# A change to a kernel

A Trainium2 kernel in Tile. Each change is traced through the code before it is run; then its result is given, and at the end why.

## The inputs

From the reference program:

~~~python
kernel_name = 'mk_conv_preact_d4_conv_nchw256_f1c7cb'
~~~

The reference program's inputs, by name, type and shape:

~~~text
x: float32 [4, 256, 56, 56]
L0_conv_reduce_w: float32 [64, 256]
L0_conv_reduce_b: float32 [64]
L0_conv_span_w: float32 [784, 64]
L0_conv_span_b: float32 [784]
L1_conv_w1: float32 [256, 256, 3, 3]
L1_conv_g1: float32 [256]
L1_conv_b1: float32 [256]
L1_conv_rm1: float32 [256]
L1_conv_rv1: float32 [256]
L1_conv_w2: float32 [256, 256, 3, 3]
L1_conv_g2: float32 [256]
L1_conv_b2: float32 [256]
L1_conv_rm2: float32 [256]
L1_conv_rv2: float32 [256]
L2_conv_w1: float32 [64, 256]
L2_conv_bn1_gamma: float32 [64]
L2_conv_bn1_beta: float32 [64]
L2_conv_bn1_mean: float32 [64]
L2_conv_bn1_var: float32 [64]
L2_conv_w2: float32 [784, 64]
L2_conv_b2: float32 [784]
L2_conv_bn2_gamma: float32 [256]
L2_conv_bn2_beta: float32 [256]
L2_conv_bn2_mean: float32 [256]
L2_conv_bn2_var: float32 [256]
L3_conv_W: float32 [256, 256]
L3_conv_b: float32 [256]
~~~

## The kernel

This version passes the check below. Parts that the changes do not touch are left out, as marked.

~~~python
from contextlib import ExitStack
import numpy as np
import concourse.bass as bass
import concourse.tile as tile
from concourse import mybir
from concourse._compat import with_exitstack
from concourse.masks import make_identity
F32 = mybir.dt.float32
AF = mybir.ActivationFunctionType
ALU = mybir.AluOpType
PSUM = bass.MemoryType.PSUM
DRAM = bass.MemoryType.DRAM
P = 128
B, C, H, W = 4, 256, 56, 56
NB = C // P
# ... lines 16 to 18 left out
R = 64
G, GC = 16, 16
GB = P // GC
KK = 7
CR = 8
NCHUNK = H // CR
# ... lines 25 to 28 left out
Q = QY * QX
NTY, NTX = -(-H // TY), W // TX
NT = NTY * NTX
TP = TY * TX
# ... lines 33 to 35 left out
ZN = ZF + Q
PB = 3
# ... lines 38 to 41 left out
WT, WPOS = W // 4, 6
CV_ROWS = 20
C1_ROWS = [(0, 20), (20, 38), (38, 56)]
C2_ROWS = [(0, 16), (16, 36), (36, 56)]
ST_ROWS = 4
(L1_G1, L1_B1, L1_M1, L1_V1, L1_G2, L1_B2, L1_M2, L1_V2, L2_G, L2_B, L2_M, L2_V, L3_B) = range(13)
(L0_RB, L2_G1, L2_B1, L2_M1, L2_V1) = range(5)
def run(g):
    for _ in g:
        pass
# ... lines 52 to 71 left out
):
    nc = tc.nc
    const = ctx.enter_context(tc.tile_pool(name="const", bufs=1))
    small = ctx.enter_context(tc.tile_pool(name="small", bufs=3))
    dram = ctx.enter_context(tc.tile_pool(name="dram", bufs=1, space=DRAM))
    arena = ctx.enter_context(tc.tile_pool(name="arena", bufs=1))
    def new_block():
        return arena.tile([P, HW], F32, name="xs", bufs=3)
    def new_h():
        return arena.tile([P, NT * TP], F32, name="hp")
    xv = x.rearrange("b (cb p) h w -> b cb p (h w)", p=P)
    ov = out.rearrange("b (cb p) h w -> b cb p (h w)", p=P)
# ... lines 84 to 87 left out
    src = [[[xv[b, cb] for cb in range(NB)] for b in range(B)], stage(1), stage(2), stage(3)]
    z2_dram = dram.tile([P, G // 2, ZN], F32, name="z2_dram")
    zb2_dram = dram.tile([Q, G, TP], F32, name="zb2_dram")
# ... lines 91 to 140 left out
    norms = [[[norm_sb[:, i, b, k, :] for k in range(2)] for b in range(B)] for i in range(4)]
    def new_sums(n, pool, bufs=2):
        return pool.tile([P, n, 6], F32, name="st", bufs=bufs)
    def norm_steps(st, one_bank, layer, b, cb):
        rstd, shift = (t[:, cb : cb + 1] for t in norms[layer][b])
        mv = small.tile([P, 2], F32, name="mv")
        nc.vector.bn_aggr(mv, st)
        yield
        ps = one_bank()
        nc.tensor.matmul(ps[:, 0:1], gavg_sb, mv[:, 0:1], start=True, stop=True)
        yield
        gm = small.tile([P, 1], F32, name="gm")
        nc.vector.tensor_copy(gm, ps[:, 0:1])
        d = small.tile([P, 1], F32, name="d")
        nc.vector.tensor_sub(d, mv[:, 0:1], gm)
        nc.vector.tensor_mul(d, d, d)
        nc.vector.tensor_add(d, d, mv[:, 1:2])
        yield
        ps = one_bank()
        nc.tensor.matmul(ps[:, 0:1], gavg_sb, d, start=True, stop=True)
        yield
        rsqrt_eps(rstd, ps[:, 0:1], GN_EPS)
        yield
        nc.vector.scalar_tensor_tensor(shift, gm, -1.0, rstd, ALU.mult, ALU.mult)
        yield
# ... lines 166 to 175 left out
                    reason="program order",
                )
            last[i.engine] = i
    def field(t):
        return t[:, ZF : ZF + KK * QX].rearrange("p (y x) -> p y x", x=QX)[:, :, :KK]
    def load_block(dst, block, parts=1):
        n = NCHUNK // parts
# ... lines 183 to 189 stand in the diff
            work = es.enter_context(tc.tile_pool(name="iwork", bufs=2))
            banks = es.enter_context(tc.tile_pool(name="banks", bufs=4, space=PSUM))
            def two_banks():
                return banks.tile([P, 2, 512], F32, name="ps")
            def one_bank():
                return two_banks()[:, 0, :]
            def warm(n):
                ps = one_bank()
                for _ in range(n):
                    nc.tensor.matmul(ps[:, :P], ident_sb, ident_sb, start=True, stop=True)
            def load(b, cb, parts=1):
                xs_of[b, cb] = new_block()
                load_block(xs_of[b, cb], xin[b][cb], parts)
            for cb in range(NB):
                if (0, cb) not in xs_of:
                    load(0, cb, 3)
            red_sb = wpool.tile([P, NB, 2, R], F32, name="red_sb")
            for i in range(2):
                nc.scalar.dma_start(red_sb[:, :, i], red.rearrange("(cb p) r -> p cb r", p=P))
            z_sb = wpool.tile([P, G // 2, ZN], F32, name="z_sb")
            zb_sb = wpool.tile([Q, G, TP], F32, name="zb_sb")
            def make_tables(z_sb, zb_sb, span, sb, scratch, eng, copy):
                n = NB * KK * KK * GB
                taps = scratch[:, :n].rearrange("p (cb k g) -> p cb k g", cb=NB, g=GB)
                for i in range(2):
                    for cb in range(NB):
                        eng.dma_start(taps[i * R : (i + 1) * R, cb], span[cb * R : (cb + 1) * R])
                bias_g = scratch[:, n : n + KK * KK].rearrange("p (y x) -> p y x", y=KK)
                bias_f = scratch[:, n + KK * KK : n + KK * KK + ZN]
                for i in range(2):
                    eng.dma_start(
                        bias_g[i * R : i * R + G].rearrange("g y x -> g (y x)"),
                        sb.rearrange("(g i) k -> g i k", i=GC)[:, 0, :],
# ... lines 223 to 226 left out
                for i in range(2):
                    half = slice(i * R, (i + 1) * R)
# ... lines 229 to 236 left out
                for i in range(2):
                    half = slice(i * R, i * R + G)
                    copy(field(bias_f[half]), bias_g[half])
                pair = two_banks()
                for p in range(TP):
                    k, i = divmod(p, 2)
                    half = slice(i * R, i * R + G)
# ... lines 244 to 256 left out
            def sums(b, cb):
                st = new_sums(NCHUNK, work, 3)
# ... lines 259 to 262 left out
            sums_of = {}
            units = [(b, cb) for b in range(B) for cb in range(NB)]
            columns = [(b, cb, tx) for b, cb in units for tx in range(NTX)]
# ... lines 266 to 268 left out
            def next_strip():
# ... lines 270 to 272 left out
                rstd, shift = (t[:, cb : cb + 1] for t in norms[layer][b])
                st = strip_sb
# ... lines 275 to 290 left out
            def next_windows():
# ... lines 292 to 301 left out
                for j in range(1, TY):
# ... lines 303 to 305 left out
                    eng = nc.sync if layer == 2 or j == 1 else nc.gpsimd
                    eng.dma_start(xw[Q - cut : Q, at : at + n, :], xw[:cut, 1 : 1 + n, :])
            h_of = {}
            def bottleneck(b):
                rstd, shift = norms[layer][b]
# ... lines 311 to 367 left out
            def tap_matrices(b, cb, hooks):
                hp = h_of[b]
                kt = big.tile([Q, GB, TP // PB, NT, PB], F32, name="kt")
                for n in range(GB // 2 * TP // PB):
                    gp, pb = divmod(n, TP // PB)
# ... lines 373 to 385 left out
                    if n % 4 == 1:
                        for i in range(2):
                            for k in range(PB):
                                nc.scalar.activation(
# ... lines 390 to 392 left out
                                    bias=zb_sb[:, cb * GB + g0 + i, p0 + k : p0 + k + 1],
# ... lines 394 to 406 left out
            def apply(b, cb, kt, tx, xw):
                img = xs_of[b, cb].rearrange("p (h w) -> p h w", w=W)
                y0 = 0
                for ng, tys, nty, rows in O_PARTS:
                    pair = two_banks()
                    nb, m = len(tys), ng * GC
                    v = pair[:, :nb, : ng * nty * TP].rearrange("p i (e n) -> p i e n", e=ng)
# ... lines 414 to 426 left out
                    un = work.tile([P, 2, O_PARTS[0][3] // 2 * TX], F32, name="un")
                    un = un.rearrange("p i n -> p (i n)")[:, : rows * TX]
                    part = un.rearrange("p (i n) -> p i n", i=nb)
                    if layer == 0:
                        nc.scalar.mul(part, o[0], bn["par"][ng][:, 0:1])
                    else:
                        nc.scalar.activation(
                            part, o[0], AF.Identity, bias=bn["t4"][:, cb : cb + 1], scale=bn["s4"][ng][:, 0, cb : cb + 1]
                        )
                    for e in range(1, ng):
                        s = bn["par"][ng][:, e : e + 1] if layer == 0 else bn["s4"][ng][:, e, cb : cb + 1]
                        nc.vector.scalar_tensor_tensor(part, o[e], s, part, ALU.mult, ALU.add)
                    dst = img[:, y0 : y0 + rows, tx * TX : (tx + 1) * TX]
                    y0 += rows
                    u = un.rearrange("p (r x) -> p r x", x=TX)
                    if layer == 0:
                        nc.gpsimd.tensor_tensor(dst, u, dst, ALU.add)
                    else:
# ... lines 445 to 453 stand in the diff
                nc.gpsimd.memset(one, 1.0)
                m2_of = [wpool.tile([H, W], F32, name=f"m2_{cb}") for cb in range(NB)]
                half = wpool.tile([P, H], F32, name="half")
                nc.gpsimd.memset(half, 0.0)
                first_of, cf_of = {}, {}
            def gx_tile():
                return work.tile([P, CR * W], F32, name="gx", bufs=3)
            def dead(b, cb, at, n):
                if b < B - 1:
                    return xs_of[b, cb][:, at : at + n]
                if None not in xs_of:
                    xs_of[None] = new_block()
                return xs_of[None][:, at : at + n]
            def channel_mean(b, cb):
                xs = xs_of[b, cb]
                rstd, shift = norms[3][b]
                if cb == 0:
                    first_of[b] = small.tile([P, NB], F32, name="first")
                nc.vector.tensor_scalar(
                    first_of[b][:, cb : cb + 1],
                    xs[:, 0:1],
                    rstd[:, cb : cb + 1],
                    shift[:, cb : cb + 1],
                    ALU.mult,
                    ALU.add,
# ... lines 479 to 485 stand in the diff
                ps = one_bank()
                pair = two_banks()
                for j in range(4):
                    at = slice(32 * j, 32 * j + 32)
                    nc.tensor.matmul(ps[at, 0:1], by[1], one, start=True, stop=True)
                for j in range(NCHUNK):
                    at = slice(32 * (j % 4), 32 * (j % 4) + 32)
                    nc.tensor.matmul(
                        pair[at, j // 4, : CR * W], by[0], xs[:, j * CR * W : (j + 1) * CR * W], start=True, stop=True
                    )
                add = small.tile([P, 1], F32, name="add")
                nc.vector.tensor_copy(add, ps[:, 0:1])
# ... lines 498 to 506 stand in the diff
            def gate_factors(b):
                w3_sb = [dead(b, 1, 4 * CR * W + ci * C, C) for ci in range(NB)]
                for ci in range(NB):
                    nc.sync.dma_start(w3_sb[ci], w3[ci * P : (ci + 1) * P])
                cf = small.tile([P, NB], F32, name="cf")
                cf_of[b] = cf
                yield
                for co in range(NB):
                    ps = one_bank()
                    for ci in range(NB):
                        nc.tensor.matmul(
                            ps[:, 0:1],
                            w3_sb[ci][:, co * P : (co + 1) * P],
# ... lines 520 to 523 left out
                    nc.scalar.activation(
                        cf[:, co : co + 1], ps[:, 0:1], AF.Sigmoid, bias=cp[:, co, L3_B : L3_B + 1]
                    )
                yield
                ps = one_bank()
                for i in range(2):
                    at = slice(i * R, i * R + W)
                    for cb in range(NB):
                        nc.tensor.matmul(
                            ps[at, :H],
                            m2_of[cb],
                            cs_sb[:, i * H : (i + 1) * H],
                            start=(cb == 0),
                            stop=(cb == NB - 1),
                        )
                yield
                for i in range(2):
                    at = slice(i * R, i * R + W)
                    nc.vector.tensor_copy(half[at], ps[at, :H])
                yield
                ps = one_bank()
                nc.tensor.matmul(ps[:H, :W], half, cs2_sb, start=True, stop=True)
                scale = small.tile([P, NB], F32, name="gscale")
                bias = small.tile([P, NB], F32, name="gbias")
                nc.vector.tensor_mul(scale, cf, norms[3][b][0])
                nc.vector.tensor_scalar_add(scale, scale, 1.0)
# ... lines 550 to 556 stand in the diff
            sf_of, gate_of = {}, {}
            def gate_chunk(b, j, cb):
                rstd, shift = norms[3][b]
                at = slice(j * CR * W, (j + 1) * CR * W)
                if cb == 0:
                    sf_of[b] = work.tile([P, CR * W], F32, name="sfb", bufs=2)
                    nc.gpsimd.dma_start(sf_of[b], sf_dram[b][j : j + 1].to_broadcast([P, CR * W]))
                sf = sf_of[b]
                xs = gx_tile()
                nc.gpsimd.dma_start(xs, xout[b][cb][:, at])
                yield
                xn = work.tile([P, CR * W], F32, name="gn", bufs=1)
                nc.gpsimd.tensor_scalar(
                    xn, xs, rstd[:, cb : cb + 1], shift[:, cb : cb + 1], ALU.mult, ALU.add
                )
                scale, bias = (t[:, cb : cb + 1] for t in gate_of[b])
                nc.gpsimd.tensor_scalar(xs, xs, scale, bias, ALU.mult, ALU.add)
                nc.gpsimd.tensor_tensor(xn, xn, sf, ALU.mult)
# ... lines 575 to 582 stand in the diff
                    for r in range(CR):
                        y = j * CR + r
                        nc.tensor.matmul(
                            sf[:, r * W : (r + 1) * W],
                            half[:, y : y + 1].to_broadcast([P, P]),
                            cs2_sb,
                            start=True,
# ... lines 590 to 604 stand in the diff
                for n in at:
                    hooks.setdefault(n, []).append(step(g))
            def norm_of(layer, b, cb, st):
                return norm_steps(st, one_bank, layer, b, cb)
            hooks0 = {}
            if layer == 0:
                since = mark()
                scratch = new_block()
                warm(12)
                run(make_tables(z_sb, zb_sb, span, sb, scratch, nc.scalar, nc.scalar.copy))
                warm(8)
                for cb in range(NB):
                    run(sums(0, cb))
                    run(norm_of(0, 0, cb, sums_of[0, cb]))
                run(bottleneck(0))
# ... lines 620 to 628 stand in the diff
            def last_column(sums):
                return lambda: sums(NTX - 1)
            def load_step(b, cb):
                return lambda: load(b, cb)
            chunks, begun = [], [0, 0]
            def advance(i):
                def go():
                    if begun[i] < len(chunks):
                        next(chunks[begun[i]], None)
# ... lines 638 to 640 left out
            def tables2():
                scratch = room["rows"] = new_block()
# ... lines 643 to 646 left out
                yield from make_tables(z2, zb2, span2, sb2, scratch, nc.sync, nc.vector.tensor_copy)
                nc.sync.dma_start(z2_dram, z2)
                nc.sync.dma_start(zb2_dram, zb2)
            prev = None
            for u, (b, cb) in enumerate(units):
                hooks = hooks0 if u == 0 else {}
                if prev is not None:
# ... lines 654 to 663 stand in the diff
                if b + 1 < B:
                    n = 16 if layer == 0 else (26, 21)[cb]
                    hooks.setdefault(n, []).append(load_step(b + 1, cb))
                if layer == 0 and cb == 1 and b + 1 < B:
                    place(hooks, norm_of(0, b + 1, 0, sums_of[b + 1, 0]), (15, 19, 20, 24, 25, 26))
                if layer == 0 and b == B - 1:
                    if cb == 0:
                        g2 = tables2()
                    hooks.setdefault(16, []).append(step(g2) if cb == 0 else ahead[0])
                kt = tap_matrices(b, cb, hooks)
                early = [[] for _ in range(NTX)]
                late = [[] for _ in range(NTX)]
                if b + 1 < B:
                    if layer == 0:
                        g = sums(b + 1, cb)
                        if cb == 0:
                            for tx in range(NTX):
                                late[tx].append(step(g))
                        else:
                            late[0] += [step(g)] * 4
                            late[1] += [step(g)] * 4
                            def norm_last():
                                yield from norm_of(0, b + 1, 1, sums_of[b + 1, 1])
                            g = norm_last()
                            late[1].append(step(g))
                            late[2] += [step(g)] * 2
                            late[3] += [step(g)] * 3
                            g = bottleneck(b + 1)
                            late[3].append(step(g))
                            late[4] += [step(g)] * 3
                            late[5] += [step(g)] * 3
                    elif cb == 1:
                        g = bottleneck(b + 1)
                        late[0].append(step(g))
                        for tx in range(1, 6):
                            late[tx].append(step(g))
                        early[6].append(step(g))
                if layer == 2 and b > 0:
                    if cb == 0:
                        chunks.extend(gate_chunk(b - 1, j, c) for j in range(NCHUNK) for c in range(NB))
# ... lines 704 to 706 left out
                if layer == 0 and b == B - 1:
                    for tx in range(6) if cb == 0 else range(3):
                        late[tx].append(step(g2) if cb == 0 else ahead[1 + tx])
                last = u == len(units) - 1
                st = small.tile([P, NTX, 6], F32, name="st_last", bufs=1) if last else new_sums(NTX, work, 3)
                img = xs_of[b, cb].rearrange("p (h w) -> p h w", w=W)
                def column_sums(tx, st=st, img=img):
                    nc.vector.bn_stats(st[:, tx, :], img[:, :, tx * TX : (tx + 1) * TX])
# ... lines 715 to 721 left out
                        column_sums(tx - 1)
                    for f in late[tx]:
                        f()
                if layer == 0 or b + 1 < B:
                    (nc.gpsimd if layer == 0 else nc.sync).dma_start(xout[b][cb], xs_of[b, cb])
                prev = b, cb, st, column_sums
# ... lines 728 to 739 stand in the diff
    def load_rows(i, xin):
        y0, y1 = C1_ROWS[i % 3]
        lo, hi = max(0, y0 - 1), min(H, y1 + 1)
        n = (CV_ROWS + 2) * W
        for ci in range(NB):
            dst = room["rows"][:, ci * n : ci * n + (hi - lo) * W]
            nc.sync.dma_start(dst, xin[i // 3][ci][:, lo * W : hi * W])
    def raw_weights(ci, part, parts, eng):
        n = 9 * C // parts
        t = room["h" if ci == 0 else "v2"]
        w = wc1[ci * P : (ci + 1) * P].rearrange("c k n -> c (k n)")
        eng.dma_start(t[:, part * n : (part + 1) * n], w[:, part * n : (part + 1) * n])
    def begin_conv():
        room["v2"] = new_block()
        load_rows(0, src[1])
        raw_weights(1, 0, 1, nc.sync)
    def begin_weights(part):
        if part == 0:
            room["h"] = new_h()
        raw_weights(0, part, 3, nc.scalar)
    def conv_layer(xin, xout, st, ahead):
        with ExitStack() as es:
            wpool = es.enter_context(tc.tile_pool(name="cw", bufs=1))
            work = es.enter_context(tc.tile_pool(name="cwork", bufs=2))
            mm_ps = es.enter_context(tc.tile_pool(name="cmm_ps", bufs=8, space=PSUM))
            def one_bank():
                return mm_ps.tile([P, 512], F32, name="mm")
            tt, stt = nc.vector.tensor_tensor, nc.vector.scalar_tensor_tensor
            KS, K2 = (1, 2, 3, 4, 0, 5), (1, 2, 3)
            u1_sb = wpool.tile([P, NB, 3, WPOS, C], F32, name="u1_sb")
            ux_sb = wpool.tile([P, NB, len(K2), C], F32, name="ux_sb")
            u2_sb = wpool.tile([P, NB, 3, WPOS, C], F32, name="u2_sb")
            room["xr"] = new_block()
            NY, NX = NB * CV_ROWS * WT, CV_ROWS * W
            n_xr = [0]
            def new_xr():
                n_xr[0] += 1
                at = (n_xr[0] - 1) % 2 * NX
                return room["xr"][:, at : at + NX]
            last_y = wpool.tile([P, NY], F32, name="last_y")
            def y_tile(k):
                if k < 5:
                    return room["h"][:, k * NY : (k + 1) * NY]
                return room["xr"][:, 2 * NX : 2 * NX + NY] if k == 5 else last_y
# ... lines 784 to 795 stand in the diff
                    w = wc[ci * P : (ci + 1) * P].rearrange("c (y x) n -> c y x n", y=3)
                    nc.sync.dma_start(u[:, ci, :, 0, :], w[:, :, 0, :])
                    nc.sync.dma_start(u[:, ci, :, 5, :], w[:, :, 2, :])
                    us = [u[:, ci, :, k, :] for k in range(WPOS)]
                    if raw is None:
                        w1 = new_xr()[:, : 3 * C].rearrange("p (y n) -> p y n", y=3)
                        nc.scalar.dma_start(w1, w[:, :, 1, :])
                        ws.append((us[0], w1, us[5], *us[1:5]))
                    else:
                        r = raw[ci][:, : 9 * C].rearrange("p (y x n) -> p x y n", y=3, x=3)
                        ws.append((r[:, 0], r[:, 1], r[:, 2], *us[1:5]))
                yield
                for w0, w1, w2, u1, u2, u3, u4 in ws:
                    tt(u2, w0, w2, ALU.add)
                    tt(u1, u2, w1, ALU.add)
                    tt(u2, u2, w1, ALU.subtract)
                    yield
                for w0, w1, w2, u1, u2, u3, u4 in ws:
                    stt(u4, w2, 4.0, w0, ALU.mult, ALU.add)
                    stt(u3, w1, 2.0, u4, ALU.mult, ALU.add)
                    stt(u4, w1, -2.0, u4, ALU.mult, ALU.add)
                    yield
            def column_weights(ci, k0, k1):
                w0, w1, w2 = (u1_sb[:, ci, y, k0:k1, :] for y in range(3))
                x = ux_sb[:, ci, k0 - 1 : k1 - 1, :]
                s = new_v2()[:, : (k1 - k0) * C].rearrange("p (k n) -> p k n", n=C)
                tt(s, w0, w2, ALU.add)
                tt(x, s, w1, ALU.subtract)
                tt(w1, s, w1, ALU.add)
            ph1 = wpool.tile([P, 4, CV_ROWS + 2, NB, WT + 1], F32, name="ph1")
            nc.gpsimd.memset(ph1[:, 0, :, :, 0:1], 0.0)
            nc.gpsimd.memset(ph1[:, 1, :, :, WT : WT + 1], 0.0)
            ph2 = wpool.tile([P, 4, H + 2, NB, WT + 1], F32, name="ph2")
# ... lines 829 to 841 left out
            v_of, v2_of, xr_of = {}, {}, {}
# ... lines 843 to 845 left out
            def load_residual(i, co):
                y0, y1 = C2_ROWS[i % 3]
                xr = new_xr()
                xr_of[i, co] = xr
                nc.sync.dma_start(xr[:, : (y1 - y0) * W], xin[i // 3][co][:, y0 * W : y1 * W])
            def phases(i):
                y0, y1, lo, hi = rows1(i)
                n, r0 = y1 - y0 + 2, lo - (y0 - 1)
                rstd, shift = norms[1][i // 3]
# ... lines 855 to 858 left out
                for ci in range(NB):
                    at = ci * (CV_ROWS + 2) * W
                    xr = room["rows"][:, at : at + (hi - lo) * W].rearrange("p (r t j) -> p j r t", t=WT, j=4)
# ... lines 862 to 867 left out
            def transform(v, ph, n):
                by = [ph[:, j].rearrange("p r c t -> p (r c) t") for j in range(4)]
                d = [t[:, :, :WT] for t in by] + [t[:, :, 1:] for t in by[:2]]
                vs = [v[:, k, : n * NB] for k in range(WPOS)]
                stt(vs[4], d[2], -4.0, d[4], ALU.mult, ALU.add)
                yield
                stt(vs[3], d[1], -4.0, d[3], ALU.mult, ALU.add)
                yield
                tt(vs[1], vs[4], vs[3], ALU.add)
                yield
                tt(vs[2], vs[4], vs[3], ALU.subtract)
                yield
                tt(vs[3], d[4], d[2], ALU.subtract)
                yield
                tt(vs[4], d[3], d[1], ALU.subtract)
                yield
                tt(vs[0], d[0], d[2], ALU.subtract)
                yield
                stt(vs[0], vs[3], 0.25, vs[0], ALU.mult, ALU.add)
                yield
                tt(vs[5], d[5], d[3], ALU.subtract)
                yield
                stt(vs[5], vs[4], -4.0, vs[5], ALU.mult, ALU.add)
                yield
                stt(vs[3], vs[4], 2.0, vs[3], ALU.mult, ALU.add)
                yield
                stt(vs[4], vs[4], -4.0, vs[3], ALU.mult, ALU.add)
                yield
            def new_v(key):
                v_of[key] = work.tile([P, WPOS, (CV_ROWS + 2) * NB, WT], F32, name="v")
                return v_of[key]
            def input1(i):
                y0, y1, _, _ = rows1(i)
                n = y1 - y0 + 2
                yield from transform(new_v((1, i)), ph1[:, :, :n], n)
# ... lines 903 to 918 stand in the diff
            def conv1(i, after, tail):
                y0, y1, _, _ = rows1(i)
                n = y1 - y0
                m = n // 2 * WT
                y_of = {}
                def y(name):
                    if name not in y_of:
                        t = {1: 0, 2: 1, 3: 2, "a": 3, "ya": 4, "yd": 5, "b": 6}[name]
                        y_of[name] = y_tile(t)[:, : NB * n * WT]
                    return y_of[name]
# ... lines 929 to 935 stand in the diff
                        for v2, e, u in ((va, 0, u1), (va, 1, ux), (vb, 0, u0), (vb, 1, u2)):
                            ps = one_bank()
                            banks.append(ps[:, : NB * m])
                            for co in range(NB):
                                for ci in range(NB):
                                    nc.tensor.matmul(
                                        ps[:, co * m : (co + 1) * m],
                                        u[ci][:, co * P : (co + 1) * P],
                                        v2[:, e, : n // 2, ci * WT : (ci + 1) * WT],
# ... lines 945 to 950 stand in the diff
                        o = y(k).rearrange("p (r e t) -> p e r t", e=2, t=WT)
                        rows_of = lambda t: t.rearrange("p (r t) -> p r t", t=WT)
                        tt(o[:, 0], rows_of(h), rows_of(m2), ALU.add)
                        tt(h, h, m2, ALU.subtract)
# ... lines 955 to 962 stand in the diff
                    else:
                        for co in range(NB):
                            ps = one_bank()[:, : n * WT]
                            j = 0
                            for ci in range(NB):
                                for dy in range(3):
                                    nc.tensor.matmul(
                                        ps,
                                        u1_sb[:, ci, dy, k, co * P : (co + 1) * P],
# ... lines 972 to 976 left out
                            at = slice(co * n * WT, (co + 1) * n * WT)
# ... lines 978 to 980 left out
                            elif k == 2:
                                tt(a, q, ps, ALU.add)
                                tt(q, ps, q, ALU.subtract)
                            elif k == 3:
                                nc.scalar.copy(t, ps)
                            elif k == 4:
                                tt(b, t, ps, ALU.add)
                                tt(t, t, ps, ALU.subtract)
                            elif k == 0:
                                stt(ya, a, -1.0 / 6, ps, ALU.mult, ALU.add)
                            else:
                                stt(yd, q, 1.0 / 6, ps, ALU.mult, ALU.add)
                            run_all(after[2 * s + co])
                        if k == 0:
                            stt(y("ya"), y("b"), 1.0 / 24, y("ya"), ALU.mult, ALU.add)
# ... lines 996 to 1000 left out
                def outputs(*js):
                    for j in js:
# ... lines 1003 to 1005 left out
                        for co in range(NB):
                            nc.scalar.activation(
# ... lines 1008 to 1010 left out
                                bias=bn["t1"][:, co : co + 1],
                                scale=s1[:, co : co + 1],
                            )
                tail += [lambda: outputs(0, 2), lambda: outputs(3, 1)]
            def conv2(i, after, sums, tail):
# ... lines 1016 to 1019 left out
                rstd, shift2 = norms[1][bb][0], shift_of[bb]
# ... lines 1021 to 1026 left out
                for co in range(NB):
# ... lines 1028 to 1087 left out
                    if co == 0:
                        for at, f in zip((7, 9), rest):
                            after[at].append(f)
                    else:
                        tail += rest
            def step(g):
                return lambda: next(g, None)
            def place(after, g, at):
                for k in at:
                    after[k].append(step(g))
# ... lines 1098 to 1100 left out
            order.append((2, n_chunks - 1))
            sums_of = {}
            since = mark()
            weights1, weights2 = row_weights(u1_sb, wc1, (room["h"], room["v2"])), row_weights(u2_sb, wc2)
            next(weights1)
            ps = one_bank()
            for _ in range(28):
                nc.tensor.matmul(ps[:, :P], ident_sb, ident_sb, start=True, stop=True)
            for _ in range(NB):
                next(weights1)
            run(phases(0))
            load_rows(1, xin)
            g = input1(0)
            for _ in range(4):
                next(g)
            run(weights1)
            run(g)
            scales(0)
            tail1, tail2, slow = [], [], [norm_steps(st, one_bank, 1, B - 1, NB - 1)]
# ... lines 1120 to 1132 stand in the diff
                            place(after, phases(i + 1), range(1, 10))
                            if i + 2 < n_chunks:
                                after[9].append(lambda i=i: load_rows(i + 2, xin))
                    else:
                        j = nxt[1]
                        place(after, phases(j), [k // 2 for k in range(8)])
                        after[3].append(lambda: load_rows(j + 1, xin))
# ... lines 1140 to 1152 stand in the diff
                    after[1] += tail2
                    tail2 = []
                    load_residual(i, 0)
                    after[1].append(lambda i=i: load_residual(i, 1))
# ... lines 1157 to 1180 stand in the diff
    def begin_last():
# ... lines 1182 to 1189 stand in the diff
        w = w.reshape(NB, GB, KK * KK, R).transpose(0, 3, 2, 1)
        return w.reshape(NB * R, KK * KK, GB)
    def span_bias(b):
        return np.repeat(b.reshape(G, KK * KK), GC, axis=0)
    def conv(w):
        return w.transpose(1, 2, 3, 0).reshape(C, 9, C)
    cpar = [f[f"L1_conv_{n}"] for n in ("g1", "b1", "rm1", "rv1", "g2", "b2", "rm2", "rv2")]
    cpar += [f[f"L2_conv_bn2_{n}"] for n in ("gamma", "beta", "mean", "var")]
    cpar += [f["L3_conv_b"]]
    rpar = [f["L0_conv_reduce_b"]]
    rpar += [f[f"L2_conv_bn1_{n}"] for n in ("gamma", "beta", "mean", "var")]
    n = np.arange(H)
    angle = 2.0 * np.pi * ((n[:, None] * n[None, :]) % H) / H
    cos, sin = np.cos(angle), np.sin(angle)
    cs2 = np.zeros((P, W))
    cs2[:W] = cos
    cs2[R : R + W] = -sin
    arrays = {
        "x": f["x"],
        "red0": f["L0_conv_reduce_w"].T,
        "red2": f["L2_conv_w1"].T,
        "span0": span(f["L0_conv_span_w"]),
        "span2": span(f["L2_conv_w2"]),
        "sb0": span_bias(f["L0_conv_span_b"]),
        "sb2": span_bias(f["L2_conv_b2"]),
# ... lines 1215 to 1220 left out
        "cs": np.concatenate([cos, sin], axis=1).astype(np.float32),
        "cs2": cs2.astype(np.float32),
    }
    return {k: np.ascontiguousarray(v) for k, v in arrays.items()}
def kernel(**inputs):
# ... lines 1226 to 1229 left out
    for name, a in _layout(inputs).items():
        arrays[f"in_{name}_dram"] = a
        args.append(
            nc.dram_tensor(f"in_{name}_dram", a.shape, mybir.dt.from_np(a.dtype), kind="ExternalInput").ap()
        )
    args.append(nc.dram_tensor("out_0_dram", (B, C, H, W), F32, kind="ExternalOutput").ap())
# ... lines 1236 to 1239 left out
~~~

## The check

Each version is built for the chip and then run in the instruction-level simulator with its race detector on. The run must end, and the outputs must be finite and agree with the reference within bounds. A version can fail by a data race, a semaphore race, a deadlock, NaN or inf, wrong values, a read of memory that it has not written, or a refusal by the build. The simulator fills memory that was never written with NaN and refuses most reads of bytes that still belong to an earlier tile. Tile gives a tile its slot at its first write; tiles of one tag take their slots in the order in which the code first writes them, while other ready work may be reordered; a deadlock over slots is found when the kernel is built.

## Change 1, to the kernel above

~~~diff
--- before.py
+++ after.py
@@ -183,7 +183,7 @@
         for j in range(0, NCHUNK, n):
             at = slice(j * CR * W, min(j + n, NCHUNK) * CR * W)
             nc.sync.dma_start(dst[:, at], block[:, at])
-    def involution_layer(layer, xin, xout, red, span, sb, xs_of, ahead=None):
+    def involution_layer(layer, xin, xout, red, span, sb, xs_of, ahead=None, pending=None):
         with ExitStack() as es:
             wpool = es.enter_context(tc.tile_pool(name="iw", bufs=1))
             big = es.enter_context(tc.tile_pool(name="ibig", bufs=1))
@@ -445,9 +445,9 @@
                         nc.vector.scalar_tensor_tensor(dst, u, 0.0, dst, ALU.max, ALU.add)
             if layer == 2:
                 cs_sb = wpool.tile([H, 2 * H], F32, name="cs_sb")
-                nc.scalar.dma_start(cs_sb, cs)
+                nc.sync.dma_start(cs_sb, cs)
                 cs2_sb = wpool.tile([P, W], F32, name="cs2_sb")
-                nc.scalar.dma_start(cs2_sb, cs2)
+                nc.sync.dma_start(cs2_sb, cs2)
                 cmean = wpool.tile([P, 32], F32, name="cmean")
                 nc.gpsimd.memset(cmean, 1.0 / C)
                 one = wpool.tile([P, 1], F32, name="one")
@@ -479,7 +479,7 @@
                 )
                 by = []
                 for k, t in enumerate((rstd, shift)):
-                    c = small.tile([P, 32], F32, name=f"mean{k}", bufs=2)
+                    c = small.tile([P, 32], F32, name=f"mean{k}", bufs=1)
                     nc.vector.tensor_scalar_mul(c, cmean, t[:, cb : cb + 1])
                     by.append(c)
                 yield
@@ -498,9 +498,12 @@
                 for k in range(2):
                     n = min(4, NCHUNK - 4 * k)
                     ms = dead(b, cb, (2 * cb + k) * CR * W, CR * W)
-                    nc.scalar.activation(
-                        ms[: 32 * n], pair[: 32 * n, k, : CR * W], AF.Identity, bias=add[: 32 * n]
-                    )
+                    if k == 1 and (b, cb) == units[-1]:
+                        nc.vector.tensor_scalar_add(ms[: 32 * n], pair[: 32 * n, k, : CR * W], add[: 32 * n])
+                    else:
+                        nc.scalar.activation(
+                            ms[: 32 * n], pair[: 32 * n, k, : CR * W], AF.Identity, bias=add[: 32 * n]
+                        )
                     nc.sync.dma_start(m_dram[b][cb][4 * k : 4 * k + n], ms[0 : 32 * n : 32])
                 nc.sync.dma_start(m2_of[cb], m_dram[b][cb].rearrange("j (r w) -> (j r) w", w=W))
                 yield
@@ -550,7 +553,7 @@
                 nc.vector.tensor_mul(bias, cf, norms[3][b][1])
                 gate_of[b] = scale, bias
                 yield
-                sf = small.tile([H, W], F32, name="sf", bufs=1)
+                sf = dead(b, 1, 4 * CR * W + NB * C, W)[:H]
                 nc.vector.tensor_copy(sf, ps[:H, :W])
                 nc.sync.dma_start(sf_dram[b].rearrange("j (r w) -> (j r) w", w=W), sf)
                 yield
@@ -575,8 +578,30 @@
                 nc.gpsimd.tensor_tensor(xs, xs, xn, ALU.add)
                 nc.gpsimd.dma_start(ov[b, cb][:, at], xs)
                 yield
-            def last_gates(b):
+            last_xn = {}
+            def last_normed(b):
+                h = new_h()
+                for j in range(NCHUNK):
+                    for cb in range(NB):
+                        rstd, shift = norms[3][b]
+                        xn = h[:, j * CR * W : (j + 1) * CR * W] if cb == 0 else gx_tile()
+                        last_xn[j, cb] = xn
+                        nc.scalar.activation(
+                            xn,
+                            xs_of[b, cb][:, j * CR * W : (j + 1) * CR * W],
+                            AF.Identity,
+                            bias=shift[:, cb : cb + 1],
+                            scale=rstd[:, cb : cb + 1],
+                        )
+                        yield
+            def last_gates(b, normed):
                 rstd, shift = norms[3][b]
+                inv = small.tile([P, 1], F32, name="inv", bufs=1)
+                nc.vector.reciprocal(inv, rstd[:, 1:2])
+                cfx = small.tile([P, 1], F32, name="cfx", bufs=1)
+                nc.vector.tensor_add(cfx, cf_of[b][:, 1:2], inv)
+                back = small.tile([P, 1], F32, name="back", bufs=1)
+                nc.vector.scalar_tensor_tensor(back, shift[:, 1:2], -1.0, inv, ALU.mult, ALU.mult)
                 for j in range(NCHUNK):
                     at = slice(j * CR * W, (j + 1) * CR * W)
                     sf = one_bank()[:, : CR * W]
@@ -590,15 +615,17 @@
                             stop=True,
                         )
                     for cb in range(NB):
-                        xs = xs_of[b, cb][:, at]
-                        xn = gx_tile()
-                        nc.scalar.activation(
-                            xn, xs, AF.Identity, bias=shift[:, cb : cb + 1], scale=rstd[:, cb : cb + 1]
-                        )
-                        nc.vector.scalar_tensor_tensor(xn, sf, cf_of[b][:, cb : cb + 1], xn, ALU.add, ALU.mult)
-                        eng = nc.vector if cb == 1 else nc.gpsimd
-                        eng.tensor_tensor(xs, xs, xn, ALU.add)
-                        (nc.sync if cb == 1 else nc.gpsimd).dma_start(ov[b, cb][:, at], xs)
+                        if (j, cb) not in last_xn:
+                            next(normed)
+                        xs, xn = xs_of[b, cb][:, at], last_xn[j, cb]
+                        f = cfx if cb == 1 else cf_of[b][:, cb : cb + 1]
+                        nc.vector.scalar_tensor_tensor(xn, sf, f, xn, ALU.add, ALU.mult)
+                        if cb == 0:
+                            nc.gpsimd.tensor_tensor(xs, xs, xn, ALU.add)
+                            nc.gpsimd.dma_start(ov[b, cb][:, at], xs)
+                        else:
+                            nc.scalar.activation(xs, xn, AF.Identity, bias=back)
+                            nc.sync.dma_start(ov[b, cb][:, at], xs)
             def step(g):
                 return lambda: next(g, None)
             def place(hooks, g, at):
@@ -620,9 +647,10 @@
                 batch_norms()
             else:
                 since = mark()
-                nc.scalar.dma_start(z_sb, z2_dram)
-                nc.scalar.dma_start(zb_sb, zb2_dram)
+                nc.sync.dma_start(z_sb, z2_dram)
+                nc.sync.dma_start(zb_sb, zb2_dram)
                 run(bottleneck(0))
+                hooks0[3] = list(pending[0])
             next_strip()
             for i in range(NXW):
                 hooks0.setdefault(2 + 5 * i, []).extend((next_windows, next_strip))
@@ -654,10 +682,16 @@
                     pb, pc, st, last_sums = prev
                     hooks.setdefault(1, []).append(last_column(last_sums))
                     place(hooks, norm_of(layer + 1, pb, pc, st), (2, 6, 7, 11, 12, 13))
+                    if layer == 2 and u < 3:
+                        g = norm_of(2, B - 1, u - 1, pending[1][u - 1])
+                        place(hooks, g, (19, 20, 22, 23, 25, 26))
                     if layer == 2:
                         place(hooks, channel_mean(pb, pc), (13, 17))
                         if pc == 1:
                             place(hooks, gate_factors(pb), (17, 24, 27, 28, 30, 31))
+                        elif pb == B - 1:
+                            factors = gate_factors(pb)
+                            place(hooks, factors, (20,))
                     if layer == 2 and cb == 1 and b > 0:
                         for n in (16, 22, 28):
                             hooks.setdefault(n, []).extend((next_gate, next_load))
@@ -728,12 +762,20 @@
             b, cb, st, last_sums = prev
             last_sums(NTX - 1)
             if layer == 2:
-                run(norm_of(layer + 1, b, cb, st))
-                factors = gate_factors(b)
+                norm = norm_of(layer + 1, b, cb, st)
+                warm(6)
+                run(norm)
+                warm(4)
                 run(channel_mean(b, cb))
-                for _ in range(4):
+                normed = last_normed(b)
+                for _ in range(6):
+                    next(normed)
+                warm(16)
+                next(factors)
+                warm(8)
+                for _ in range(2):
                     next(factors)
-                last_gates(b)
+                last_gates(b, normed)
             in_order(since)
             return st
     room = {}
@@ -784,12 +826,11 @@
             n_v2, n_h = [0], [0]
             def new_v2():
                 n_v2[0] += 1
-                at = (n_v2[0] - 1) % 4 * NY
+                at = (n_v2[0] - 1) % 5 * NY
                 return room["v2"][:, at : at + NY]
             def new_half():
                 n_h[0] += 1
-                at = 4 * NY + (n_h[0] - 1) % 2 * (NY // 2)
-                return room["v2"][:, at : at + NY // 2]
+                return room["v2" if n_h[0] % 2 else "xr"][:, 5 * NY : 5 * NY + NY // 2]
             def row_weights(u, wc, raw=None):
                 ws = []
                 for ci in range(NB):
@@ -903,16 +944,16 @@
             def input2(i):
                 y0, y1 = C2_ROWS[i % 3]
                 yield from transform(new_v((2, i)), ph2[:, :, y0 : y1 + 2], y1 - y0 + 2)
-            def columns(i, k):
+            def columns(i, k, half):
                 y0, y1, _, _ = rows1(i)
                 m = (y1 - y0) // 2
                 v = v_of[1, i][:, k].rearrange("p (r e c) t -> p e r (c t)", e=2, c=NB)
                 d = [v[:, 0, :m], v[:, 1, :m], v[:, 0, 1 : m + 1], v[:, 1, 1 : m + 1]]
-                for pair in (((1, 2, ALU.add), (2, 1, ALU.subtract)), ((0, 2, ALU.subtract), (1, 3, ALU.subtract))):
-                    t = new_v2().rearrange("p (e r n) -> p e r n", e=2, n=NB * WT)
-                    v2_of.setdefault((i, k), []).append(t)
-                    for e, (p, q, op) in enumerate(pair):
-                        tt(t[:, e, :m], d[p], d[q], op)
+                t = v2_of[i, k, half] = new_v2().rearrange("p (e r n) -> p e r n", e=2, n=NB * WT)
+                pairs = ((1, 2, ALU.add), (2, 1, ALU.subtract)), ((0, 2, ALU.subtract), (1, 3, ALU.subtract))
+                for e, (p, q, op) in enumerate(pairs[half]):
+                    tt(t[:, e, :m], d[p], d[q], op)
+            FIRST = [(K2[0], 0), (K2[0], 1), (K2[1], 0), (K2[1], 1), (K2[2], 0)]
             def run_all(items):
                 while items:
                     items.pop(0)()
@@ -929,7 +970,8 @@
                 v = v_of[1, i]
                 for s, k in enumerate(KS):
                     if k in K2 and i > 0:
-                        va, vb = v2_of[i, k]
+                        va = v2_of[i, k, 0]
+                        vb = v2_of[i, k, 1] if k != K2[2] else last_v2
                         ux = [ux_sb[:, ci, k - 1] for ci in range(NB)]
                         u0, u1, u2 = ([u1_sb[:, ci, y, k] for ci in range(NB)] for y in range(3))
                         banks = []
@@ -945,6 +987,9 @@
                                         start=(ci == 0),
                                         stop=(ci == NB - 1),
                                     )
+                        if s == 0:
+                            columns(i, K2[2], 1)
+                            last_v2 = v2_of[i, K2[2], 1]
                         m1, m2, m0, m3 = banks
                         h = new_half()[:, : NB * m]
                         nc.scalar.copy(h, m1)
@@ -955,8 +1000,6 @@
                         run_all(after[2 * s])
                         stt(o[:, 0], o[:, 0], 0.5, rows_of(m0), ALU.mult, ALU.add)
                         stt(o[:, 1], rows_of(h), 0.5, rows_of(m3), ALU.mult, ALU.subtract)
-                        if s == 0:
-                            columns(i, K2[2])
                         if k == 2:
                             tt(y("a"), y(1), y(2), ALU.add)
                             tt(y(1), y(2), y(1), ALU.subtract)
@@ -1120,13 +1163,14 @@
             for s, (conv, i) in enumerate(order):
                 after = [[] for _ in range(12)]
                 for g in slow:
+                    after[5].append(step(g))
                     after[11].append(step(g))
                 nxt = order[s + 1] if s + 1 < len(order) else None
                 if conv == 1:
                     run_all(tail1)
                     if nxt[0] == 2:
                         j = nxt[1]
-                        place(after, input2(j), [k // 2 for k in range(12)])
+                        place(after, input2(j), (1, 1, 3, 3, 5, 5, 6, 7, 8, 9, 10, 10))
                         if j == 0:
                             place(after, weights2, (3, 5, 7, 9, 11))
                         if i + 1 < n_chunks:
@@ -1140,13 +1184,18 @@
                         place(after, input1(j), [4 + k // 2 for k in range(12)])
                         for k, (ci, k0, k1) in enumerate(((0, 1, 3), (1, 1, 3), (0, 3, 4), (1, 3, 4))):
                             after[(4, 5, 9, 10)[k]].append(lambda ci=ci, k0=k0, k1=k1: column_weights(ci, k0, k1))
-                        after[10].append(lambda: columns(1, K2[0]))
-                        after[11].append(lambda: columns(1, K2[1]))
+                        for n, (k, half) in enumerate(FIRST):
+                            after[10 if n < 2 else 11].append(lambda k=k, half=half: columns(1, k, half))
                         after[11].append(step(weights2))
                     conv1(i, after, tail1)
                 else:
                     if i % 3 == 0:
-                        sums_of[i // 3] = [new_sums(H // ST_ROWS, work, 4) for _ in range(NB)]
+                        sums_of[i // 3] = [
+                            new_sums(H // ST_ROWS, work, 4)
+                            if i // 3 < B - 1
+                            else small.tile([P, H // ST_ROWS, 6], F32, name=f"st_c{co}", bufs=1)
+                            for co in range(NB)
+                        ]
                     for k, f in enumerate(tail1):
                         after[k].append(f)
                     tail1 = []
@@ -1157,24 +1206,21 @@
                     if nxt is not None and nxt[0] == 1:
                         j = nxt[1]
                         place(after, input1(j), [1 + k // 2 for k in range(12)])
-                        for k in range(2):
-                            after[5 + k].append(lambda j=j, k=k: columns(j, K2[k]))
+                        for n, (k, half) in enumerate(FIRST):
+                            after[(4, 5, 6, 6, 7)[n]].append(lambda j=j, k=k, half=half: columns(j, k, half))
                     elif nxt is not None:
                         place(after, input2(nxt[1]), [1 + k // 2 for k in range(12)])
                     if i % 3 == 2 and i + 1 < n_chunks:
                         after[8].append(lambda i=i: scales(i // 3 + 1))
                     if i % 3 == 0 and i > 0:
-                        slow = [norm_steps(sums_of[i // 3 - 1][co], one_bank, 2, i // 3 - 1, co) for co in range(NB)]
+                        slow += [norm_steps(sums_of[i // 3 - 1][co], one_bank, 2, i // 3 - 1, co) for co in range(NB)]
                     if nxt == (2, n_chunks - 1):
                         after[2].append(ahead)
                     conv2(i, after, sums_of[i // 3], tail2)
-            for f in tail2:
-                f()
             for g in slow:
                 run(g)
-            for co in range(NB):
-                run(norm_steps(sums_of[B - 1][co], one_bank, 2, B - 1, co))
             in_order(since)
+            return tail2, sums_of[B - 1]
     ahead = [begin_conv] + [lambda part=part: begin_weights(part) for part in range(3)]
     st = involution_layer(0, src[0], src[1], red0, span0, sb0, {}, ahead)
     blocks = {}
@@ -1182,8 +1228,8 @@
         for cb in range(NB):
             blocks[0, cb] = new_block()
             load_block(blocks[0, cb], src[2][0][cb])
-    conv_layer(src[1], src[2], st, begin_last)
-    involution_layer(2, src[2], src[3], red2, span2, sb2, blocks)
+    pending = conv_layer(src[1], src[2], st, begin_last)
+    involution_layer(2, src[2], src[3], red2, span2, sb2, blocks, pending=pending)
 def _layout(inputs):
     f = {k: np.asarray(v) for k, v in inputs.items()}
     def span(w):
~~~

### Trace

1. The hunks, in order.
- `involution_layer` gains `pending`.
- `cs_sb`, `cs2_sb` loads move from the ACT queue to SP.
- Tags `mean0`, `mean1` go from 2 slots to 1.
- The last unit's k=1 evacuation of `pair` moves to VectorE.
- `sf` becomes a slice of `dead(b, 1, ...)`.
- New `last_normed`: `new_h()` (arena tag `hp`), tag `gx`; new tags `inv`, `cfx`, `back`.
- `last_gates` uses `last_xn`, with new algebra for cb=1.
- `z_sb`, `zb_sb` loads move to SP; `hooks0[3] = list(pending[0])`.
- Layer-2 norms of batch 3 move into units u=1,2; `factors` starts at u=7, hook 20.
- The tail is reordered, with `warm` calls on PSUM tag `ps`.
- `new_v2` ring 4→5; `new_half` alternates `v2`/`xr` at `5*NY`.
- `columns` is split by half; `FIRST`; `last_v2`.
- `slow` is stepped at 5 and 11, and `slow +=`; new `input2` positions.
- Tags `st_c0`, `st_c1` in `small` for batch 3.
- The `tail2` run and final norms leave `conv_layer`, which returns `tail2, sums_of[B - 1]`.

2. Ring sizes. HW = 3136, WT = 14, NY = 2·20·14 = 560, NX = 1120. `v2` holds five slots in 0..2800 and a half in 2800..3080, under 3136. In `xr`, `y_tile(5)` covers 2240..2800 and the half covers 2800..3080. The ranges are disjoint and in bounds.

3. Does the five-slot ring overwrite a live view? For chunk j, `FIRST` fills slots a..e with (1,0), (1,1), (2,0), (2,1), (3,0). At s=0 the matmuls read a and b, then `columns(i, K2[2], 1)` writes a, traced after those reads. s=1 reads c, d; s=2 reads e and `last_v2` = a. Six allocations per chunk shift the start by one, and the next `FIRST` runs in the conv2 step, after all of these reads. In the first chunk, four `column_weights` scratches are consumed at once at after[4,5,9,10], before `columns` wraps onto them. Each overwrite follows its last reader.

4. Is `v_of[1, j]` written before `columns` reads it? In the conv2 step the 12 transform steps sit at after 1,1,2,2,...,6,6. `vs[1]` is final at step 3 (after[2]) and read at after[4], [5]. `vs[2]` is final at step 4 and read at after[6]. `vs[3]` is final at step 11 (after[6]) and read at after[7]. In the first chunk the steps end at after[9] and `columns` runs at 10 and 11. Both orders hold.

5. New `input2(j)` positions start at after[1] and allocate tag `v` (2 slots), after `run_all(tail1)` as before. `conv1` calls `after[2*s+co]` for s up to 5, so index 10 is reached. The writers of `ph2` rows are in left-out lines.

6. `slow`. Each generator has six steps and now takes two per order step. `slow +=` keeps older generators, and exhausted ones return None. At i = 3, 6, 9 two generators run together, holding two `gm` tiles of three slots. `for g in slow: run(g)` finishes any remainder. Earlier stepping reads `sums_of[i//3-1]` at after[5] of the next order step, after `after[1] += tail2` has completed those sums.

7. The moved tail. `tail2` after the last `conv2` holds `rest` of co=1 (`else: tail += rest`). Before the change it ran inside `with ExitStack() as es:` of `conv_layer`. Now `return tail2, sums_of[B - 1]` leaves the stack, closing `cw`, `cwork` and `cmm_ps`, and the closures run at hook n=3 of unit 0 in layer 2. Do they touch tiles of closed pools? The change moves batch 3's sums into `small` and the diff leaves `rest` alone. The body of `rest` (lines 1028 to 1087) is left out. What is printed: the residual buffers are `room["xr"]` slices and `y_tile(k)` for k ≤ 5 are `room["h"]` and `room["xr"]`, all arena tiles; only `last_y` is in `wpool`.

8. Arena slots with the tail delayed. Tag `xs` has 3 slots, and conv holds `rows`, `v2`, `xr`. `begin_last` takes two blocks, released by `rows` and `v2`; the last chunk's `phases` (for `rows`) and conv1 (for `v2`), their last printed readers, precede it in `order` or are waited for at first write. If the tail reads `xr`, it is released after hook 3 of u=0. The third block is requested by `load_step(1, 0)` at hook 26, later, so no cycle forms.

9. Tag `hp` has one slot. `run(bottleneck(0))` sets `h_of[0]`, which `tap_matrices` reads, and it is traced before hook 3. If `bottleneck` takes `new_h()` and `rest` still reads `room["h"]`, the write would wait on a reader traced later, inside `in_order(since)`: a cycle. Both deciding bodies are left out. The printed lines do not establish it.

10. Is `norms[2][3]` written before use? The placement of `norm_of(2, 3, u-1, ...)` lies under `if prev is not None`, so u = 1, 2 give cb 0, 1 with six hooks. `st_c1` is complete after u=0 hook 3. First use is `bottleneck(3)` at u=5 and strips near u=6. The PSUM tiles come from layer 2's `one_bank`. The `gm` tiles of the layer-3 norm (hooks 2–13) are finished by hook 19, so the slots suffice.

11. `factors` at u=7: prev = (3,0), so `elif pb == B - 1` fires. Hook 20 loads `w3_sb` into `dead(3,1,...)`, which is `xs_of[None]`, first written at hook 17 by `channel_mean(3,0)`. Offsets: `ms` 0..896 (cb 0) and 896..1792 (cb 1); `w3_sb` 1792..2304; `sf` 2304..2360. All disjoint. For b<3, `sf` writes `xs_of[b,1]` after `channel_mean` has read it and after the store to `xout`.

12. Tail steps. One `next` at hook 20, then one (`cf`, needing `first_of[3]`, complete after `run(channel_mean)`), then two (row transform, `half` copy). That equals the earlier four. `warm(8)` allocates before the transform's `ps`.

13. Tag `gx`, 3 slots. Six `next(normed)` give (0,0)…(2,1): three `gx` tiles. `last_gates` handles j=0..2, releasing each at `activation(xs, xn, ..., bias=back)`. At (3,0) `next(normed)` yields (3,0), then (3,1), in step through (6,1), 14 yields. The three early writes need the `gate_chunk` tiles of batch 2 released. Their draining is in left-out lines. `h` needs 3136 columns of NT·TP, with NTY rounded up, so it fits. Its slot is free once `tap_matrices` of u=7 is done.

14. Algebra for cb=1. xs = (xn − shift)·inv, so xs + (sf+cf)·xn = (sf + cf + inv)·xn − shift·inv. `cfx` = cf+inv and `back` = −shift·inv match. The VectorE operands have one PSUM tensor input and SBUF pointer scalars. `tensor_scalar_add` on `pair[:96, 1]` reads a different bank from ScalarE's `pair[:, 0]`. With one slot, `mean{k}` is read at hook 17, before the next write.

15. Weighing. No printed line shows a fault. The open risks lie in unseen code: `tail2` touching a closed pool or `room["h"]`. The riskiest visible access is `columns(i, K2[2], 1)` overwriting slot a, closed by its position after the s=0 matmuls. The forecast is a pass.

Verdict before the run: it passes the check (chance of passing: 62 in 100).

### Result

The version deadlocked.

~~~text
DeadlockException: Deadlock detected!
Tile xs_14373 (needed by I-14374, InstDMACopy from kernel.py::185) is waiting for a slot of tag 'xs' (without tag= or offset=, a tile's tag is its name) of pool 'arena' (bufs=3); all of that tag's slots are held by xs_11751, xs_12415, xs_13306.
If the tiles on a line above must be live at the same time, raise bufs= for their tag or give some of them another tag.
  line 1282, in kernel: with tile.TileContext(nc) as tc:
~~~

## Trying a fix

The load at line 185 needs xs_14373, while tag 'xs' in `arena` (bufs=3) is held by xs_11751, xs_12415 and xs_13306. Allocation order likely makes these blocks (0,1), (1,0), (1,1), and the new one (2,0). In layer 2, unit 2 places `load_step(2, 0)` at hook 26 and `gate_factors(0)` at 17, 24, 27, 28, 30, 31. Its last use of block (0,1) used to be the `w3_sb` matmuls at 24. The change's `sf = dead(b, 1, ...)` adds a write and a DMA read at 31, behind the load under `in_order(since)`: a cycle. Unit 4 repeats it. A repair can trace the load after that use. Moving the hook needs no extra SBUF, while restoring the `small` tile would. At 31, `place` has already appended the generator step, so the load follows it.

~~~diff
--- before.py
+++ after.py
@@ -697,5 +697,5 @@
                             hooks.setdefault(n, []).extend((next_gate, next_load))
                 if b + 1 < B:
-                    n = 16 if layer == 0 else (26, 21)[cb]
+                    n = 16 if layer == 0 else (31, 21)[cb]
                     hooks.setdefault(n, []).append(load_step(b + 1, cb))
                 if layer == 0 and cb == 1 and b + 1 < B:
~~~

The sixth `gate_factors` step now precedes the load in every cb=0 unit, so the oldest block's last reader is traced before its slot is requested. Hook 31 is already in use, and the block is first needed in the following cb=1 unit's `bottleneck`. The cb=1 load at 21 still follows `channel_mean` at 17. No space is added. The remaining risk is a second fault in the tail, such as tag `gx` or `hp`, or a left-out reader; a pass is likelier. Chance of passing: 84 in 100.

The patched version passed the check.

The run confirms that the build gets past this slot wait and the check passes; the patched version was not run on a chip. The patch cures the fault and keeps every part of the change, but traces the load of layer 2's cb=0 units five hooks later, also in unit 0, where no `gate_factors` step is placed. "In every cb=0 unit" is false: only units 2 and 4 have both the step and the load. That `bottleneck` uses the block first rests on left-out lines. So does the cycle's link through `in_order(since)`: of its body little more is printed than `reason="program order"` and `last[i.engine] = i`.

## Why change 1 failed

The rule that decides the case: a tile keeps its slot until its last access, and a full tag blocks the first write of its next tile. The check's description and the message give the waiting for slots; the order of the two DMAs comes from the hook numbers and from `in_order(since)`. Before the change `sf` had its own tile in `small`, so the block's last access was the `w3_sb` matmuls at hook 24, ahead of the load at 26.

On a chip. The build stops while the instructions are being ordered, so no program exists and nothing reaches a chip.

The trace in hindsight. Step 11 stopped short: "For b<3, `sf` writes `xs_of[b,1]` after `channel_mean` has read it and after the store to `xout`." That sentence and its offsets hold, but the step tested only overlap and data order and never asked when the slot is released.

Step 8 counted `xs` slots only up to `load_step(1, 0)` in unit 0 and did not go on to unit 2. Two printed lines set side by side show the fault: `(17, 24, 27, 28, 30, 31)` for the steps and `(26, 21)[cb]` for the load.

Step 15's "No printed line shows a fault" is therefore false, and so are its placing of the open risks in unseen code and its forecast of a pass. The code behind the risks of steps 7 and 9, the moved `tail2` and `room["h"]`, is unchanged in the patched version, and the check found no fault there.

To carry over. When scratch data moves into the spare bytes of a tile from a tag with few slots, find that tile's new last access and compare it with the point where the next tile of the tag is first written. If no other slot of the tag can come free and the last access must itself wait for that first write, through the order of a queue, as here, or through a dependency, the two wait on each other.
